# A change to a kernel

A Trainium2 kernel in raw Bass. Each change is traced through the code before it is run; then its result is given, and at the end why.

## The inputs

The reference program's inputs, by name, type and shape:

~~~text
x: float32 [6250, 256]
src: int32 [100000]
dst: int32 [100000]
edge_weight: float32 [100000]
L0_gnn_eps: float32 [1]
L0_gnn_W1: float32 [256, 256]
L0_gnn_b1: float32 [256]
L0_gnn_g1: float32 [256]
L0_gnn_be1: float32 [256]
L0_gnn_W2: float32 [256, 256]
L0_gnn_b2: float32 [256]
L0_gnn_g2: float32 [256]
L0_gnn_be2: float32 [256]
L0_ffn_Wr: float32 [256, 8]
L0_ffn_br: float32 [8]
L0_ffn_ln_g: float32 [8, 256]
L0_ffn_ln_b: float32 [8, 256]
L0_ffn_W1: float32 [8, 256, 1024]
L0_ffn_b1: float32 [8, 1024]
L0_ffn_W2: float32 [8, 1024, 256]
L0_ffn_b2: float32 [8, 256]
L1_gnn_c1_w1: float32 [256, 256]
L1_gnn_c1_b1: float32 [256]
L1_gnn_c1_w2: float32 [256, 256]
L1_gnn_c1_b2: float32 [256]
L1_gnn_c1_g: float32 [256]
L1_gnn_c1_b: float32 [256]
L1_gnn_bn1_g: float32 [256]
L1_gnn_bn1_b: float32 [256]
L1_gnn_c2_w1: float32 [256, 256]
L1_gnn_c2_b1: float32 [256]
L1_gnn_c2_w2: float32 [256, 256]
L1_gnn_c2_b2: float32 [256]
L1_gnn_c2_g: float32 [256]
L1_gnn_c2_b: float32 [256]
L1_gnn_bn2_g: float32 [256]
L1_gnn_bn2_b: float32 [256]
L1_ffn_sW1: float32 [256, 256]
L1_ffn_sb1: float32 [256]
L1_ffn_sW2: float32 [256, 128]
L1_ffn_sb2: float32 [128]
L1_ffn_sW3: float32 [128, 256]
L1_ffn_sb3: float32 [256]
L1_ffn_eW1: float32 [4, 256, 128]
L1_ffn_eb1: float32 [4, 128]
L1_ffn_eW2: float32 [4, 128, 64]
L1_ffn_eb2: float32 [4, 64]
L1_ffn_eW3: float32 [4, 64, 256]
L1_ffn_eb3: float32 [4, 256]
L1_ffn_gW: float32 [256, 4]
L1_ffn_gb: float32 [4]
~~~

## The kernel

This version passes the check below. Parts that the changes do not touch are left out, as marked.

~~~python
from contextlib import ExitStack
import numpy as np
import concourse.bass as bass
from concourse import mybir
F32 = mybir.dt.float32
I32 = mybir.dt.int32
I16 = mybir.dt.int16
BF16 = mybir.dt.bfloat16
ALU = mybir.AluOpType
ACT = mybir.ActivationFunctionType
AX = mybir.AxisListType
P = 128
N = 6250
D = 256
KD = D // P
NB = 50
FULL = N // P
REST = N - FULL * P
BLK = 2 * P
NJ = NB // 2
LAST = N - (NJ - 1) * BLK
EDGES = 100000
SRC, DST, WEIGHT = range(3)
EPT = 784
G = 4
NG = EPT // G
GE = G * P
GR = NG // 2
RING = 7
LEAD = 3
UN = 6
LR = RG = 3
COPIES = 3
MSG = LR * G * D
X_PART = 16
PROW = 6 * 2 * GE + 17 * D
SUM_ROWS = NB * P + P
ZERO = 17 * D
EPS = 1e-5
E8, H = 8, 1024
# ... lines 41 to 49 stand in the diff
CLAMPED = "node numbers are clamped to 0..N-1 before the ranges are made"
def take(eng, sem, n=1):
    eng.wait_ge(sem, n)
    eng.sem_inc(sem, -n)
def chain(eng, ins, sem):
    ins.then_inc(sem, 1)
    take(eng, sem)
# ... lines 57 to 61 left out
        def sb(what, shape, dt=F32):
            return ctx.enter_context(nc.sbuf_tensor(f"{tag}_{what}", shape, dt))
        def sem(what):
            used.append(nc.alloc_semaphore(f"{tag}_{what}"))
            return used[-1]
# ... lines 67 to 70 left out
def flat(t):
    return t[:].rearrange("p a b -> p (a b)")
def carve(area, start, shape):
    size = int(np.prod(shape))
    v = area[:, start:start + size]
    if len(shape) == 2:
        v = v.rearrange("p (a b) -> p a b", b=shape[1])
    if len(shape) == 3:
        v = v.rearrange("p (a b c) -> p a b c", b=shape[1], c=shape[2])
    return v
# ... lines 81 to 83 left out
def prepare(nc, c, a):
    def run(block, sb, sem):
# ... lines 86 to 91 left out
        at = 3 * size + ZERO
# ... lines 93 to 105 left out
        def load_x(eng, lo, hi, part):
            eng.dma_start(c.X[:, lo:hi, :], a["x"][lo * P:hi * P, :].rearrange("(t p) d -> p t d", p=P)).then_inc(c.x_in[part], 16)
        @block.sync
        def _(sp):
            full = EDGES // GE
# ... lines 111 to 113 left out
            for n, i in enumerate(order):
# ... lines 115 to 118 left out
                sp.dma_start(raw[i][even:full - GR, GE:2 * GE],
                             e[(GR + even) * GE:full * GE].rearrange("(r e) -> r e", e=GE)).then_inc(edges_in[i], 16)
                sp.dma_start(raw[i][full - GR:full - GR + 1, GE:GE + EDGES % GE],
                             e[full * GE:EDGES].rearrange("(r e) -> r e", r=1)).then_inc(edges_in[i], 16)
            sp.dma_start(c.eps[:], a["L0_gnn_eps"][None, :].to_broadcast([P, 1])).then_inc(c.eps_in, 16)
# ... lines 124 to 137 left out
        def _(act):
            act.wait_ge(zero_made, 1)
            act.copy(c.zeros, zero[:, 0:1].to_broadcast([P, ZERO])).then_inc(blank, 1)
            act.wait_ge(blank, 1)
            act.wait_ge(c.x_in[1], 16 * (X_PART // 4))
            for k in range(COPIES):
                act.dma_start(c.sum_dram[k].rearrange("(p n r) d -> p n (r d)", p=P, r=ZERO // D),
                              c.zeros[:, None, :].to_broadcast([P, SUM_ROWS * D // P // ZERO, ZERO])).then_inc(c.blanked[k], 16)
        @block.gpsimd
        def _(pool):
# ... lines 148 to 154 left out
            pool.affine_select(out=c.ident[:], in_=c.ident[:], compare_op=ALU.not_equal, fill=1.0,
                               base=0, pattern=[[-1, P]], channel_multiplier=1).then_inc(consts, 1)
            pool.affine_select(out=c.upper[:], in_=c.upper[:], compare_op=ALU.is_gt, fill=0.0,
                               base=0, pattern=[[1, P]], channel_multiplier=-1).then_inc(consts, 1)
# ... lines 159 to 167 left out
            for lo, hi in ((0, 96), (96, REST)):
                pool.dma_start(c.X[lo:hi, FULL, :], a["x"][FULL * P + lo:FULL * P + hi, :]).then_inc(c.x_in[3], 16)
# ... lines 170 to 184 left out
        def _(dve):
            tt, ts = dve.tensor_tensor, dve.tensor_scalar
# ... lines 187 to 189 left out
            dve.memset(c.X[:, FULL:NB, :], 0.0).then_inc(v, 1)
# ... lines 191 to 201 left out
            dve.tensor_reduce(range_f[:, :, 0], keys, AX.X, ALU.min).then_inc(v, 1)
            dve.tensor_reduce(range_f[:, :, 1], keys, AX.X, ALU.max).then_inc(v, 1)
# ... lines 204 to 210 left out
            for h in range(2):
                tt(range_rows.rearrange("k (h r w) -> k h r w", h=2, w=2)[:, h],
                   range_f[:, h, None, :].to_broadcast([GR, GR, 2]), c.ident[0:GR, 0:GR, None].to_broadcast([GR, GR, 2]), ALU.mult).then_inc(v, 1)
# ... lines 214 to 225 left out
            row_of, other = c.row_of, c.other
# ... lines 227 to 248 left out
def scattered_sum(nc, c, a):
# ... lines 250 to 252 left out
    def run(block, sb, sem):
        tf = flat(c.T)
        msg = carve(tf, 0, (LR * G, D))
        at = MSG + LR * GE // 2
# ... lines 257 to 263 left out
        goal, idx = sb("goal", [P, LR, G]), sb("idx", [P, LR, G], I32)
# ... lines 265 to 277 left out
        x_rows, x_cols, seven = sb("x_rows", [P, 2, D]), sb("x_cols", [P, 2 * KD, P]), c.ps[7]
# ... lines 279 to 309 left out
        def _(sp):
            def lane(i, h):
# ... lines 312 to 355 left out
        def _(act):
# ... lines 357 to 366 left out
            def now(i, h):
# ... lines 368 to 376 left out
                for q in range(2):
                    ins = act.activation(msg[:, r * G + q * 2:r * G + q * 2 + 2, :].rearrange("p j d -> p (j d)"), out[s][q][:], ACT.Copy)
# ... lines 379 to 454 left out
        def _(dve):
            tt, ts = dve.tensor_tensor, dve.tensor_scalar
            def lane_firsts(i, h):
                g, r = i * UN + h, h % LR
                lane = lanes_of(c, h)
                dve.wait_ge(c.lane_in[h], i * 16 + 16)
                take(dve, same_free[r])
                for j in range(G):
                    ins = dve.scalar_tensor_tensor(same[r][:, j, :], lane[:, j * P:(j + 1) * P], c.edges[:, SRC, bass.ds(g * G + j, 1)],
# ... lines 464 to 469 left out
            def pick(g, s, key):
                take(dve, pick_free[s])
                for j in range(G):
                    ins = ts(picks[s][:, j, :], c.iota[:], key(j), c.edges[:, WEIGHT, bass.ds(g * G + j, 1)], ALU.is_equal, ALU.mult)
# ... lines 474 to 536 left out
def finish_stats(dve, act_go, act_done, c, v, at=slice(0, NB)):
    begin_stats(dve, act_go, c, v, at)
    finish_roots(dve, act_done, c, v, at)
def norm_block(act, c, out, j):
    for q in range(2):
        t = j * 2 + q
        ins = act.activation(out[:, q, :], tile_at(c.X, t), ACT.Identity,
# ... lines 544 to 551 left out
def segment_sum(nc, c, edges, take_from, add_to, ranges, next_slot, next_w):
    def run(block, sb, sem):
# ... lines 554 to 556 left out
        idx, edge = sb("idx", [P, RING, G], I32), sb("edge", [P, RING, 3, G])
# ... lines 558 to 580 left out
        def _(act):
# ... lines 582 to 585 left out
            def scale(q, h):
                act.wait_ge(landed[h], q * (16 * G) + 16 * G)
                for j in range(G):
                    m = msg[:, h * G + j, :]
                    ins = act.activation(m, m, ACT.Identity, scale=edge[:, h, WEIGHT, j:j + 1])
# ... lines 591 to 620 left out
        def _(dve):
            def matrices(h, skip, s):
                cols = c.iota[:][:, None, :].to_broadcast([P, G, P])
                keys = edge[:, h, add_to, :][:, :, None].to_broadcast([P, G, P])
                if skip is None:
                    ins = dve.tensor_tensor(hot[:, s], cols, keys, ALU.is_equal)
                else:
                    ins = dve.scalar_tensor_tensor(hot[:, s], cols, c.first[:, bass.ds(skip, 1)], keys, ALU.add, ALU.is_equal)
# ... lines 629 to 642 left out
            with dve.Fori(0, NG // RING) as q:
                last = None
                for h in range(RING):
# ... lines 646 to 649 left out
                    last = (h, *node_tiles(mybir.EngineType.DVE, q * RING + h))
# ... lines 651 to 677 left out
def pair(sem, name):
    return [sem(f"{name}{s}") for s in range(2)]
# ... lines 680 to 682 left out
    at = c.pat[name][0] + skip
# ... lines 684 to 689 left out
def store_cols(act, c, j, src, bias):
    for m in range(KD):
        ins = act.activation(c.T[:, m, bass.ds(j * BLK, BLK)], src[:, m * BLK:(m + 1) * BLK], ACT.Identity,
                             bias=bias[:, m:m + 1])
    return ins
def apply_affine(act, c, out, src, func):
    for m in range(KD):
        ins = act.activation(out[:, m, :], src[:, m, :], func, bias=c.affine[:, 1, m:m + 1], scale=c.affine[:, 0, m:m + 1])
# ... lines 698 to 704 left out
def stats_blocks(dve, c, stats, stored):
    def one(j, n):
        take(dve, stored)
        for m in range(KD):
            ins = dve.bn_stats(stats[:, m, bass.ds(j, 1), :].rearrange("p a s -> p (a s)"), c.T[:, m, bass.ds(j * BLK, n)])
# ... lines 710 to 723 left out
def summed_product(nc, c, w, w_ready, bias, gamma, beta):
# ... lines 725 to 727 left out
    def run(block, sb, sem):
# ... lines 729 to 740 left out
        def _(sp):
            def load(n):
                tiles = min(2 * CH, NB - n * 2 * CH)
                for k in range(COPIES):
                    sp.dma_start(part[n % RC][:, k, 0:tiles * D],
                                 c.sum_dram[k][0:NB * P, :].rearrange("(p t) d -> p (t d)", t=NB)[:, n * 2 * CH * D:(n * 2 * CH + tiles) * D]
                                 ).then_inc(part_in[n % RC], 16)
# ... lines 748 to 774 left out
        def _(pe):
            def turn_sum(j):
                s, last = j % 2, part_of(j)[:, COPIES - 1, :]
# ... lines 778 to 856 left out
def norm_product(nc, c, w, w_ready, bias, gamma, beta):
    def run(block, sb, sem):
# ... lines 859 to 877 left out
        def _(dve):
            stat = stats_blocks(dve, c, stats, stored)
            def store(j, s, n=BLK):
                take(dve, prod[s])
                for m in range(KD):
                    ins = dve.tensor_scalar(c.T[:, m, bass.ds(j * BLK, BLK)], out[s][:, m * BLK:(m + 1) * BLK],
# ... lines 884 to 914 left out
def norm_to_rows(nc, c):
    def run(block, sb, sem):
# ... lines 917 to 919 left out
        ready, free, turned, v = pair(sem, "ready"), pair(sem, "free"), pair(sem, "turned"), sem("v")
        col_free, lg_ready, list_ready, list_free = (pair(sem, n) for n in ("col_free", "lg_ready", "list_ready", "list_free"))
# ... lines 922 to 979 left out
def message_rows(nc, c, w, w_ready, b_dram, from_x):
    def run(block, sb, sem):
        bias = sb("bias", [P, D])
        col = [sb(f"col{s}", [P, KD, BLK]) for s in range(2)]
        row = [sb(f"row{s}", [P, 2, D]) for s in range(2)]
        rows = c.A
        turn, out = c.ps[0:2], c.ps[2:4]
        w_in, v, go, done, kept, stored = (sem(n) for n in ("w_in", "v", "go", "done", "kept", "stored"))
        h_out, stats_ready, row_free = sem("h_out"), sem("stats_ready"), pair(sem, "row_free")
        row_ready, turned, col_ready, col_free = (pair(sem, n) for n in ("row_ready", "turned", "col_ready", "col_free"))
        prod, out_free, added = pair(sem, "prod"), pair(sem, "out_free"), sem("added")
        @block.sync
        def _(sp):
            sp.dma_start(bias[:], b_dram[None, :].to_broadcast([P, D])).then_inc(w_in, 16)
            sp.wait_ge(w_in, 16)
            with sp.Fori(0, NJ) as j:
                take(sp, stored)
                sp.dma_start(c.h_dram[bass.ds(j * BLK, BLK), :].rearrange("(t p) d -> p t d", p=P),
                             rows[:, bass.ds(j * 2, 2), :]).then_inc(h_out, 16)
# ... lines 999 to 1035 left out
        def _(dve):
# ... lines 1037 to 1041 left out
            def add(j, s):
                take(dve, prod[s])
                dve.sem_inc(col_free[s], 1)
                for q in range(2):
                    dve.tensor_tensor(tile_at(rows, j * 2 + q), out[s][:, q * D:(q + 1) * D], bias[:], ALU.add).then_inc(kept, 1)
# ... lines 1047 to 1053 left out
            if from_x:
                finish_stats(dve, go, done, c, v)
                for s in range(2):
                    dve.sem_inc(row_free[s], 1)
                dve.sem_inc(stats_ready, 1)
                ahead(dve, copy, add)
            else:
                blocks(dve, add)
# ... lines 1062 to 1069 stand in the diff
    def run(block, sb, sem):
        ne = E8
        work = flat(c.T)
        n3 = NB * ne
        logit, prob, eid, cand, pick1, pick2 = (carve(work, i * n3, (NB, ne)) for i in range(6))
        small = [carve(work, 6 * n3 + i * NB, (NB,)) for i in range(12)]
        top, total, p1, p2, first = small[:5]
        tot, cum, cum2, pos = (carve(work, 3600 + i * n3, (NB, ne)) for i in range(4))
# ... lines 1078 to 1081 left out
        hot_slot = [carve(flat(c.T), 6400 + r * HB * (P + COLS), (HB, P)) for r in range(HR)]
        hot_tile = [carve(flat(c.T), 6400 + r * HB * (P + COLS) + HB * P, (HB, COLS)) for r in range(HR)]
        idx = sb("idx", [P, NB, 2])
        idx_i, lane, column, value = (sb(n, [P, NB, 2], dt) for n, dt in (("idx_i", I32), ("lane", F32), ("column", F32), ("value", F32)))
        slots = sb("slots", [P, COLS])
        lane_i, full, over = (sb(n, sh, dt) for n, sh, dt in (("lane_i", [P, NB, 2], I32), ("full", [P, COLS], F32), ("over", [P, COLS], F32)))
# ... lines 1088 to 1110 stand in the diff
                      allow_small_or_imprecise_dtypes=True).then_inc(iota_done, 1)
            pool.iota(tiles[:], pattern=[[1, COLS]], base=0, channel_multiplier=0,
# ... lines 1113 to 1119 stand in the diff
        def _(act):
            root(act, go, done, c.rstd)
            root(act, go, done, scale2)
            take(act, exp_go)
            act.activation(prob, logit, ACT.Exp).then_inc(exp_done, 1)
            act.wait_ge(scale2_ready, 1)
            for t in range(NB):
                ins = act.activation(c.A[:, t, :], c.X[:, t, :], ACT.Identity,
                                     bias=shift2[:, t:t + 1], scale=scale2[:, t:t + 1])
                if t % XC == XC - 1:
                    ins.then_inc(x_ready, 1)
# ... lines 1131 to 1147 left out
        def _(dve):
            tt, ts = dve.tensor_tensor, dve.tensor_scalar
# ... lines 1150 to 1155 left out
            ts(scale2[:], scale2[:], EPS, None, ALU.add).then_inc(go, 1)
# ... lines 1157 to 1165 left out
            dve.sem_inc(scale2_ready, 1)
            dve.wait_ge(iota_done, 4)
            chain(dve, dve.tensor_reduce(top, logit, AX.X, ALU.max), v)
            tt(logit, logit, bcast(top, ne), ALU.subtract).then_inc(exp_go, 1)
# ... lines 1170 to 1173 left out
            def choose(pick, p):
                chain(dve, dve.tensor_reduce(p, prob, AX.X, ALU.max), v)
                chain(dve, tt(cand, prob, bcast(p, ne), ALU.is_equal), v)
                chain(dve, dve.scalar_tensor_tensor(cand, cand, -BIG, eid, ALU.mult, ALU.add), v)
                chain(dve, dve.tensor_reduce(first, cand, AX.X, ALU.min), v)
                chain(dve, tt(pick, cand, bcast(first, ne), ALU.is_equal), v)
            choose(pick1, p1)
            chain(dve, dve.scalar_tensor_tensor(prob, pick1, -2.0, prob, ALU.mult, ALU.add), v)
            choose(pick2, p2)
            chain(dve, tt(total, p1, p2, ALU.add), v)
# ... lines 1184 to 1189 stand in the diff
            chain(dve, tt(pick2, pick2, bcast(real, ne), ALU.mult), v)
            tt(cand, pick1, pick2, ALU.add).then_inc(rank_go, 1)
            take(dve, rank_done)
            chain(dve, dve.tensor_copy(tot.rearrange("p t e -> p (t e)"), c.ps[5][:, 0:n3]), v)
            chain(dve, dve.tensor_copy(cum, tot), v)
# ... lines 1195 to 1214 left out
            chain(dve, tt(pos, pos, base[:, None, :].to_broadcast([P, NB, E8]), ALU.add), v)
            for i, pick in enumerate((pick1, pick2)):
                chain(dve, tt(pick, pick, pos, ALU.mult), v)
                chain(dve, dve.tensor_reduce(idx[:, :, i], pick, AX.X, ALU.add), v)
            both = lambda t: t[:].rearrange("p t i -> p (t i)")
            chain(dve, dve.tensor_copy(idx_i[:], idx[:]), v)
            ts(lane_i[:], idx_i[:], P - 1, None, ALU.bitwise_and).then_inc(v, 1)
            ts(idx_i[:], idx_i[:], P.bit_length() - 1, None, ALU.logical_shift_right).then_inc(v, 1)
            take(dve, v, 2)
            dve.tensor_copy(lane[:], lane_i[:]).then_inc(v, 1)
# ... lines 1225 to 1231 stand in the diff
            chain(dve, ts(column[:], column[:], -1.0, None, ALU.add), v)
            for q in range(n2 // HB):
                r, at = q % HR, slice(q * HB, (q + 1) * HB)
                if q >= HR:
                    take(dve, hot_free[r])
                tt(hot_slot[r], c.iota[:][:, None, :].to_broadcast([P, HB, P]), bcast(both(lane)[:, at], P), ALU.is_equal)
                for u in range(HB):
                    n = q * HB + u
                    ins = ts(hot_tile[r][:, u, :], tiles[:], both(column)[:, n:n + 1], both(value)[:, n:n + 1], ALU.is_equal, ALU.mult)
                ins.then_inc(hot_ready[r], 1)
            chain(dve, ts(tmp_t[:], tiles[:, 0:MT], end[:, 0:1], None, ALU.is_ge), v)
            for e in range(1, E8 - 1):
                chain(dve, dve.scalar_tensor_tensor(tmp_t[:], tiles[:, 0:MT], end[:, e:e + 1], tmp_t[:], ALU.is_ge, ALU.add), v)
            chain(dve, dve.tensor_copy(c.tile_expert[:], tmp_t[:]), v)
# ... lines 1246 to 1257 stand in the diff
    LOADS = 4 * 16
    last_step = lambda eng: eng.value_load(c.last_step[0:1, 0:1], min_val=STEPS_MIN - 1, max_val=MT // SLOTS - 1)
    def run(block, sb, sem):
        tf, af = flat(c.T), flat(c.A)
        WW = KD * H
        places = [(tf, 0), (tf, 2 * WW), (af, 0), (af, 2 * WW)]
# ... lines 1264 to 1270 stand in the diff
        xe = carve(rest, 3 * SLOTS * D, (KD, TOK))
        par = [carve(rest, 3 * SLOTS * D + KD * TOK + s * (2 * KD + KH), (2 * KD + KH,)) for s in range(SLOTS)]
        turn, ph, py = c.ps[0], c.ps[1:3], c.ps[3:5]
        slots = lambda name: [sem(f"{name}{s}") for s in range(SLOTS)]
        slot_in, y_done, y_free, y_out = (slots(n) for n in ("slot_in", "y_done", "y_free", "y_out"))
        rows_in, in_ready, weights_free = (slots(n) for n in ("rows_in", "in_ready", "weights_free"))
        ring_in, ring_out = (sb(n, [P, SLOTS, 2], I32) for n in ("ring_in", "ring_out"))
# ... lines 1278 to 1280 left out
        def _(sp):
            def load(i, s):
                e = sp.value_load(c.tile_expert[0:1, bass.ds(i, 1)], min_val=0, max_val=E8 - 1)
                one = lambda t: t[bass.ds(e, 1)]
                sp.dma_start(w1[s], one(a["L0_ffn_W1"]).rearrange("e (k p) h -> p (e k) h", p=P)).then_inc(slot_in[s], 16)
                sp.dma_start(w2[s], one(a["L0_ffn_W2"]).rearrange("e (k p) d -> p (e k) d", p=P)).then_inc(slot_in[s], 16)
                sp.dma_start(par[s], one(c.expert_dram).rearrange("e p w -> p (e w)")).then_inc(slot_in[s], 16)
                sp.dma_start(b2[s], one(a["L0_ffn_b2"]).to_broadcast([P, D])).then_inc(slot_in[s], 16)
            for s in range(SLOTS):
                load(s, s)
            load_w(sp, c, 0, a["L1_gnn_c1_w1"])
            load_w(sp, c, 1, a["L1_gnn_c1_w2"])
            with sp.Fori(1, last_step(sp) + 1) as q:
                for s in range(SLOTS):
                    take(sp, weights_free[s])
# ... lines 1296 to 1324 stand in the diff
                for s in range(SLOTS):
                    for k in range(KH):
                        take(act, h_ready)
                        if k == 0:
                            act.wait_ge(slot_in[s], q * LOADS + LOADS)
                        act.activation(hid[:, k, :], ph[k % 2][:, 0:TOK], ACT.Gelu,
                                       bias=par[s][:, 2 * KD + k:2 * KD + k + 1]).then_inc(g_ready, 1)
        @block.tensor
        def _(pe):
            def turn_x(q, s):
                pe.wait_ge(rows_in[s], q * 32 + 32)
                turn_to_cols(pe, c, xs[s], turn).then_inc(turned, 1)
            def body(q, s, more=True):
# ... lines 1338 to 1349 left out
                for k in range(KH):
                    if k >= KH - 2:
                        take(pe, g_ready)
                    for t in range(2):
                        mm = pe.matmul(py[t][:, 0:D], hid[:, k, t * P:(t + 1) * P], w2[s][:, k, :],
                                       start=(k == 0), stop=(k == KH - 1))
                mm.then_inc(y_sum, 1)
            turn_x(0, 0)
            last = last_step(pe)
            with pe.Fori(0, last) as q:
                for s in range(SLOTS):
                    body(q, s)
            for s in range(SLOTS):
                body(last, s, more=(s < SLOTS - 1))
        @block.vector
        def _(dve):
# ... lines 1366 to 1375 stand in the diff
            def result(q, s, more=True):
                take(dve, y_sum)
                if more:
                    index_in((q + 1) * SLOTS + s, s)
                take(dve, y_free[s])
                dve.tensor_copy(ring_out[:, s, :], c.out_idx[:, bass.ds((q * SLOTS + s) * 2, 2)]).then_inc(v, 1)
                for t in range(2):
                    dve.tensor_tensor(ys[s][:, t, :], py[t][:, 0:D], b2[s], ALU.add).then_inc(v, 1)
                take(dve, v, 3)
# ... lines 1385 to 1390 stand in the diff
            dve.sem_inc(y_read, 1)
            for s in range(SLOTS):
                dve.sem_inc(y_free[s], 1)
            scale(0, 0)
            last = last_step(dve)
            with dve.Fori(0, last) as q:
                for s in range(SLOTS):
                    scale(q + (s + 1) // SLOTS, (s + 1) % SLOTS)
                    result(q, s)
            for s in range(SLOTS):
                if s + 1 < SLOTS:
                    scale(last, s + 1)
                result(last, s, more=False)
# ... lines 1404 to 1436 stand in the diff
                             c.A[:, j * 2:j * 2 + 2, :]).then_inc(h_out, 16)
            sp.wait_ge(h_out, 16 * NJ)
        @block.gpsimd
        def _(pool):
            tt, ts = pool.tensor_tensor, pool.tensor_scalar
            for n in range(3):
                ts(mask[:, n:n + 1], c.node[:, 0:1], float(n * 32), None, ALU.is_equal).then_inc(made, 1)
            pool.memset(one[:], 1.0).then_inc(made, 1)
            take(pool, made, 4)
            pool.wait_ge(b_in, 16)
            chain(pool, pool.tensor_copy(third[:], bias[:]), made)
            tt(left[:], bias[:], third[:], ALU.subtract).then_inc(made, 1)
            ts(part[:], third[:], mask[:, 0:1], None, ALU.mult).then_inc(made, 1)
            take(pool, made, 2)
            chain(pool, pool.tensor_copy(third[:], left[:]), made)
            tt(left[:], left[:], third[:], ALU.subtract).then_inc(made, 1)
            ts(bias[:], third[:], mask[:, 1:2], None, ALU.mult).then_inc(made, 1)
            take(pool, made, 2)
            tt(part[:], part[:], bias[:], ALU.add).then_inc(made, 1)
            ts(left[:], left[:], mask[:, 2:3], None, ALU.mult).then_inc(made, 1)
# ... lines 1457 to 1461 left out
        def _(act):
            def normed(j):
                s = j % 2
                for n, (lo, hi) in enumerate(PARTS):
                    if lo == j * 2:
                        root(act, go, done, c.rstd[:, lo:hi])
                        act.wait_ge(stats_ready[n], 1)
# ... lines 1469 to 1478 left out
            def relu(j):
# ... lines 1480 to 1482 left out
                act.activation(c.A[:, j * 2:j * 2 + 2, :].rearrange("p t d -> p (t d)"), out[s][:], ACT.Relu).then_inc(stored, 1)
# ... lines 1484 to 1517 left out
        @block.vector
        def _(dve):
            def close(n):
                lo, hi = PARTS[n]
# ... lines 1522 to 1544 stand in the diff
def mlp_weights(c, a):
    af = flat(c.A)
    sw1, sw2, sw3 = carve(af, 0, (KD, D)), carve(af, 512, (KD, SH2)), carve(af, 768, (D,))
    ew1 = carve(af, 1024, (EN, KD, EH1))
    ew2, ew3 = carve(af, 2048, (EN, EH2)), carve(af, 2304, (EP, D))
# ... lines 1550 to 1556 left out
TAIL_PARTS = ((0, 4), (4, 9), (9, 15), (15, 23), (23, NJ))
POINTS = ("A", "B", "E", "C", "D")
def tail_slot(p, i):
    blocks_of = lambda n: range(*TAIL_PARTS[n]) if n < len(TAIL_PARTS) else range(0)
    slots = range(len(blocks_of(p)) - 1)
# ... lines 1562 to 1565 left out
def last_rows_and_mlp(nc, c, a, out_dram):
    ne, W = EN, 2 * max(hi - lo for lo, hi in TAIL_PARTS)
    def run(block, sb, sem):
# ... lines 1569 to 1588 left out
        residual_ready, sum_free, cols_ready, cols_free = (pair(sem, n) for n in ("residual_ready", "sum_free", "cols_ready", "cols_free"))
        turned, six_free, res_ready = sem("turned"), sem("six_free"), sem("res_ready")
        go, done, normed = sem("go"), sem("done"), sem("normed")
        row_ready, row_free = pair(sem, "row_ready"), pair(sem, "row_free")
        back, x_ready = pair(sem, "back"), pair(sem, "x_ready")
# ... lines 1594 to 1601 left out
        last = len(TAIL_PARTS) - 1
        @block.sync
        def _(sp):
            sp.dma_start(wr[:], a["L1_ffn_gW"].rearrange("(k p) n -> p k n", p=P)).then_inc(w_in, 16)
            sp.dma_start(br[:], a["L1_ffn_gb"][None, :].to_broadcast([P, ne])).then_inc(w_in, 16)
            for view, source in loads:
                sp.dma_start(view, source).then_inc(mlp_in, 16)
            for e in range(EN):
                sp.dma_start(bias3[e], a["L1_ffn_eb3"][e:e + 1, :].to_broadcast([P, D])).then_inc(bias_in, 16)
            sp.dma_start(bias3[EN], a["L1_ffn_sb3"][None, :].to_broadcast([P, D])).then_inc(bias_in, 16)
            for j in range(NJ - 1):
                sp.wait_ge(stored, j + 1)
                sp.dma_start(out_dram[j * BLK:(j + 1) * BLK, :].rearrange("(t p) d -> p t d", p=P),
                             c.X[:, j * 2:j * 2 + 2, :]).then_inc(written, 16)
            sp.wait_ge(stored, NJ)
            for lo, hi in ((0, 96), (96, REST)):
                sp.dma_start(out_dram[FULL * P + lo:FULL * P + hi, :], c.X[lo:hi, FULL, :]).then_inc(written, 16)
# ... lines 1619 to 1622 left out
        def _(pool):
            pool.iota(eid, pattern=[[0, W], [1, ne]], base=0, channel_multiplier=0,
                      allow_small_or_imprecise_dtypes=True).then_inc(made, 1)
            def normalise(blocks):
                for b in blocks:
# ... lines 1628 to 1632 left out
                    for q in range(2):
                        t = b * 2 + q
                        ins = pool.tensor_scalar(row[b % 2][:, q, :], c.X[:, t, :], c.rstd[:, t:t + 1], c.shift[:, t:t + 1],
                                                 ALU.mult, ALU.add)
                    ins.then_inc(row_ready[b % 2], 1)
# ... lines 1638 to 1653 left out
        def _(act):
# ... lines 1655 to 1665 left out
            def step(kind, b):
                if kind == "turn":
                    take(act, back[b % 2])
                    act.sem_inc(row_free[b % 2], 1)
                    act.copy(cols_block(c, b), turn_at(b)[:].rearrange("p (k n) -> p k n", k=KD)).then_inc(x_ready[b % 2], 1)
# ... lines 1671 to 1683 left out
            def upper():
# ... lines 1685 to 1688 left out
                for i in range(EN):
                    ins = act.activation(e1[:, i, :], up[1 + i // 2][:, i % 2 * BLK:(i % 2 + 1) * BLK], ACT.Relu, bias=e[:, i:i + 1])
                ins.then_inc(up_done, 1)
            def lower():
# ... lines 1693 to 1696 left out
                act.activation(h2, low[0][:, 0:BLK], ACT.Relu, bias=b).then_inc(low_done, 1)
            def spread_gates(j):
# ... lines 1699 to 1701 left out
                act.copy(gate_rows.rearrange("p q (e h) -> p q e h", h=EH2),
                         c.gate[:, j * 2:j * 2 + 2, 0:ne][:, :, :, None].to_broadcast([P, 2, ne, EH2])).then_inc(gate_spread, 1)
# ... lines 1704 to 1734 left out
                    step(*steps("A"))
# ... lines 1736 to 1743 left out
                    step(*steps("D"))
# ... lines 1745 to 1845 left out
                    step(*steps("A"))
# ... lines 1847 to 1856 left out
                    step(*steps("D"))
        @block.vector
        def _(dve):
# ... lines 1860 to 1889 left out
            def maxima(p):
# ... lines 1891 to 1894 left out
                tt(prob[:, 0:w, :], here, bcast(top[:, 0:w], ne), ALU.subtract).then_inc(exp_go, 1)
            def choices(p):
# ... lines 1897 to 1911 left out
                tt(q1[:, 0:w], p1[:, 0:w], p1[:, 0:w], ALU.subtract).then_inc(v_dve, 1)
                tt(q2[:, 0:w], p2[:, 0:w], p1[:, 0:w], ALU.subtract).then_inc(v_dve, 1)
# ... lines 1914 to 1979 left out
                    step(*steps("D"))
# ... lines 1981 to 1985 left out
def build(nc, a, out_dram):
    c = Chip()
    c.pat = {}
    at = 0
    for name, rows in (("L0_gnn_b1", 2), ("L0_gnn_g1", 2), ("L0_gnn_be1", 2), ("L0_gnn_b2", 2), ("L0_gnn_g2", 2),
# ... lines 1991 to 1994 left out
        c.pat[name] = (at, rows)
        at += rows
    assert at <= P
    for name, at, rows in (("L0_ffn_ln_g", P, KD * E8), ("L0_ffn_ln_b", P + KD * E8, KD * E8),
# ... lines 1999 to 2006 stand in the diff
    with ExitStack() as ctx:
        def sb(name, shape, dt=F32):
            return ctx.enter_context(nc.sbuf_tensor(name, shape, dt))
        c.X, c.A = sb("X", [P, NB, D]), sb("A", [P, NB, D])
        c.T = sb("T", [P, KD, NB * P])
        c.iota, c.first = sb("iota", [P, P]), sb("first", [P, NB])
# ... lines 2013 to 2018 left out
        c.row_of, c.other = flat(c.A)[:, 0:EPT], flat(c.A)[:, EPT:2 * EPT]
        c.not_after, c.blank = sb("not_after", [P, P]), sb("blank", [P, 32], BF16)
        c.zeros = flat(c.A)[:, 6 * GE:6 * GE + ZERO]
        c.prow = carve(flat(c.A), PROW, (2, P))
        c.x_in, c.eps_in = [nc.alloc_semaphore(f"x_in{i}") for i in range(4)], nc.alloc_semaphore("eps_in")
        c.par_in = nc.alloc_semaphore("par_in")
        c.lane_in = [nc.alloc_semaphore(f"lane_in{h}") for h in range(UN)]
        c.blanked = [nc.alloc_semaphore(f"blanked{k}") for k in range(COPIES)]
# ... lines 2027 to 2032 stand in the diff
        c.w_in = [nc.alloc_semaphore(f"w_in{i}") for i in range(2)]
        c.ps = [ctx.enter_context(nc.psum_tensor(f"bank{i}", [P, 512], F32)) for i in range(8)]
        col = lambda name: pcols(c, name)
        prepare(nc, c, a)
# ... lines 2037 to 2056 left out
    for name, value in inputs.items():
# ... lines 2058 to 2064 left out
~~~

## The check

Each version is built for the chip and then run in the instruction-level simulator with its race detector on. The run must end, and the outputs must be finite and agree with the reference within bounds. A version can fail by a data race, a semaphore race, a deadlock, NaN or inf, wrong values, a read of memory that it has not written, or a refusal by the build. The simulator fills memory that was never written with NaN and refuses most reads of bytes that still belong to an earlier tile.

## Change 1, to the kernel above

~~~diff
--- before.py
+++ after.py
@@ -41,9 +41,10 @@
 KH = H // P
 TOK = 256
 MT = (2 * N - E8) // TOK + E8
-SPARE = MT * TOK
+SPARE = P
 TOKEN_ROWS = NB * P
-COLS = SPARE // P
+WIDE_ROW = D + 4
+COLS = MT * TOK // P
 SLOTS_FFN = 4
 STEPS_MIN = -(-2 * N // (TOK * SLOTS_FFN))
 BIG = 1e4
@@ -1062,8 +1063,8 @@
     stage(nc, run, "message_rows")
 def bcast(ap, n):
     return ap[:, :, None].to_broadcast([ap.shape[0], ap.shape[1], n])
-def token_rows(c, k):
-    return c.y2_dram[SPARE + k * TOKEN_ROWS:SPARE + (k + 1) * TOKEN_ROWS, :]
+def token_rows(c):
+    return c.x_dram[SPARE:SPARE + TOKEN_ROWS, :].rearrange("(p t) d -> p (t d)", t=NB)
 def router(nc, c):
     HB, HR = 5, 3
     XC = 10
@@ -1088,23 +1089,23 @@
         row_of, old_mean = sb("row_of", [P, NB]), sb("old_mean", [P, NB])
         scale2, shift2 = (sb(n, [P, NB]) for n in ("scale2", "shift2"))
         hot_ready, hot_free, listed = ([sem(f"{n}{r}") for r in range(HR)] for n in ("hot_ready", "hot_free", "listed"))
-        scale2_ready, x_ready, x_out = sem("scale2_ready"), sem("x_ready"), sem("x_out")
+        scale2_ready, x_ready, x_out, gates_ready = (sem(n) for n in ("scale2_ready", "x_ready", "x_out", "gates_ready"))
         end, endi = sb("end", [P, E8]), sb("endi", [P, E8], I32)
         base, end_last = sb("base", [P, E8]), sb("end_last", [P, 1])
         tiles = sb("tiles", [P, COLS])
         tmp_t = sb("tmp_t", [P, MT])
         @block.sync
         def _(sp):
-            tokens = c.xn_dram.rearrange("(p t) d -> p (t d)", t=NB)
+            sp.dma_start(token_rows(c), flat(c.X)).then_inc(x_out, 16)
+            sp.dma_start(c.x_dram[0:SPARE, :], c.X[:, 0, :]).then_inc(x_out, 16)
+            tokens = c.xn_dram.rearrange("(p t) d -> p t d", t=NB)
             for q in range(NB // XC):
                 sp.wait_ge(x_ready, q + 1)
-                at = slice(q * XC * D, (q + 1) * XC * D)
-                sp.dma_start(tokens[:, at], flat(c.A)[:, at]).then_inc(x_out, 16)
-            for k in range(2):
-                y = token_rows(c, k).rearrange("(p t) d -> p t d", t=NB)
-                sp.dma_start(y[REST:P, FULL:NB, :], c.A[REST:P, FULL:NB, :]).then_inc(x_out, 16)
-                sp.dma_start(y[0:REST, FULL + 1, :], c.A[0:REST, FULL + 1, :]).then_inc(x_out, 16)
-            sp.wait_ge(x_out, 16 * (NB // XC + 4))
+                at = slice(q * XC, (q + 1) * XC)
+                sp.dma_start(tokens[:, at, 0:D], c.A[:, at, :]).then_inc(x_out, 16)
+            sp.wait_ge(gates_ready, 1)
+            sp.dma_start(tokens[:, :, D:D + 2], c.pick[:]).then_inc(x_out, 16)
+            sp.wait_ge(x_out, 16 * (NB // XC + 3))
         @block.gpsimd
         def _(pool):
             pool.iota(eid, pattern=[[0, NB], [1, ne]], base=0, channel_multiplier=0,
@@ -1113,7 +1114,7 @@
                       allow_small_or_imprecise_dtypes=True).then_inc(iota_done, 1)
             pool.iota(row_of[:], pattern=[[1, NB]], base=SPARE, channel_multiplier=NB,
                       allow_small_or_imprecise_dtypes=True).then_inc(iota_done, 1)
-            pool.iota(slots[:], pattern=[[P, COLS]], base=0, channel_multiplier=1,
+            pool.iota(slots[:], pattern=[[0, COLS]], base=0, channel_multiplier=1,
                       allow_small_or_imprecise_dtypes=True).then_inc(iota_done, 1)
             pool.wait_ge(iota_done, 4)
         @block.scalar
@@ -1184,6 +1185,8 @@
             chain(dve, dve.reciprocal(total, total), v)
             chain(dve, tt(c.pick[:, :, 0], p1, total, ALU.mult), v)
             chain(dve, tt(c.pick[:, :, 1], p2, total, ALU.mult), v)
+            chain(dve, tt(c.pick[:, :, 1], c.pick[:, :, 1], c.pick[:, :, 0], ALU.subtract), v)
+            dve.sem_inc(gates_ready, 1)
             real = small[7]
             chain(dve, ts(real, c.node[:], float(N), None, ALU.is_lt), v)
             chain(dve, tt(pick1, pick1, bcast(real, ne), ALU.mult), v)
@@ -1225,7 +1228,7 @@
             dve.tensor_copy(column[:], idx_i[:]).then_inc(v, 1)
             take(dve, v, 2)
             for i in range(2):
-                dve.scalar_tensor_tensor(value[:, :, i], row_of[:], float(i * TOKEN_ROWS), idx[:, :, i],
+                dve.scalar_tensor_tensor(value[:, :, i], row_of[:], float(i * TOKEN_ROWS), lane[:, :, i],
                                          ALU.add, ALU.subtract).then_inc(v, 1)
                 dve.scalar_tensor_tensor(column[:, :, i], column[:, :, i], 1.0, real, ALU.add, ALU.mult).then_inc(v, 1)
             take(dve, v, 4)
@@ -1246,12 +1249,12 @@
             for r in range(HR):
                 take(dve, listed[r])
             chain(dve, dve.scalar_tensor_tensor(full[:], c.ps[6][:, 0:COLS], 0.25, slots[:], ALU.add, ALU.add), v)
+            chain(dve, ts(c.rank[:], full[:], float(SPARE + TOKEN_ROWS), None, ALU.is_ge), v)
+            chain(dve, dve.scalar_tensor_tensor(full[:], c.rank[:], -float(TOKEN_ROWS), full[:], ALU.mult, ALU.add), v)
             dve.tensor_copy(c.out_idx[:], full[:]).then_inc(v, 1)
-            ts(over[:], full[:], float(SPARE + TOKEN_ROWS), -float(TOKEN_ROWS), ALU.is_ge, ALU.mult).then_inc(v, 1)
+            ts(over[:], full[:], -float(SPARE), 0.0, ALU.add, ALU.max).then_inc(v, 1)
             take(dve, v, 2)
-            chain(dve, ts(full[:], full[:], -float(SPARE), 0.0, ALU.add, ALU.max), v)
-            chain(dve, tt(full[:], full[:], over[:], ALU.add), v)
-            chain(dve, dve.tensor_copy(c.in_idx[:], full[:]), v)
+            chain(dve, dve.tensor_copy(c.in_idx[:], over[:]), v)
     stage(nc, run, "router")
 def expert_ffn(nc, c, a):
     SLOTS = SLOTS_FFN
@@ -1264,7 +1267,8 @@
         w1 = [carve(area, o, (KD, H)) for area, o in places]
         w2 = [carve(area, o + WW, (KH, D)) for area, o in places]
         hid = carve(tf, 4 * WW, (KH, TOK))
-        xs = [carve(tf, 4 * WW + KH * TOK + s * 2 * D, (2, D)) for s in range(SLOTS)]
+        xs = [carve(tf, 4 * WW + KH * TOK + s * 2 * WIDE_ROW, (2, WIDE_ROW)) for s in range(SLOTS)]
+        gate = sb("gate", [P, SLOTS, 2])
         rest = af[:, 4 * WW:]
         ys = [carve(rest, s * 2 * D, (2, D)) for s in range(SLOTS)]
         b2 = [carve(rest, (2 * SLOTS + s) * D, (D,)) for s in range(SLOTS)]
@@ -1296,29 +1300,33 @@
                     load(q * SLOTS + s, s)
         @block.gpsimd
         def _(pool):
-            def gather(s):
+            def gather(s, t):
+                pool.indirect_dma_start(xs[s][:, t, :], None, c.xn_dram,
+                                        bass.IndirectOffsetOnAxis(ap=ring_in[:, s, t:t + 1], axis=0)).then_inc(rows_in[s], 16)
+            def scatter(s, t):
+                pool.indirect_dma_start(c.x_dram, bass.IndirectOffsetOnAxis(ap=ring_out[:, s, t:t + 1], axis=0),
+                                        ys[s][:, t, :], None, compute_op=ALU.add).then_inc(y_out[s], 16)
+            for s in range(SLOTS):
                 take(pool, in_ready[s])
                 for t in range(2):
-                    pool.indirect_dma_start(xs[s][:, t, :], None, c.xn_dram,
-                                            bass.IndirectOffsetOnAxis(ap=ring_in[:, s, t:t + 1], axis=0)).then_inc(rows_in[s], 16)
-            def scatter(s):
-                take(pool, y_done[s])
-                for t in range(2):
-                    pool.indirect_dma_start(c.y2_dram, bass.IndirectOffsetOnAxis(ap=ring_out[:, s, t:t + 1], axis=0),
-                                            ys[s][:, t, :], None).then_inc(y_out[s], 16)
-            for s in range(SLOTS):
-                gather(s)
+                    gather(s, t)
             last = last_step(pool)
             with pool.Fori(0, last) as q:
                 for s in range(SLOTS):
-                    scatter(s)
-                    gather(s)
+                    take(pool, y_done[s])
+                    scatter(s, 0)
+                    take(pool, in_ready[s])
+                    gather(s, 0)
+                    pool.wait_ge(y_out[s], q * 32 + 16)
+                    scatter(s, 1)
+                    gather(s, 1)
                     pool.wait_ge(y_out[s], q * 32 + 32)
                     pool.sem_inc(y_free[s], 1)
             for s in range(SLOTS):
-                scatter(s)
-            for s in range(SLOTS):
-                pool.wait_ge(y_out[s], last * 32 + 32)
+                take(pool, y_done[s])
+                for t in range(2):
+                    scatter(s, t)
+                    pool.wait_ge(y_out[s], last * 32 + 16 * (t + 1))
         @block.scalar
         def _(act):
             with act.Fori(0, last_step(act) + 1) as q:
@@ -1366,10 +1374,13 @@
             def scale(q, s):
                 dve.wait_ge(slot_in[s], q * LOADS + LOADS)
                 take(dve, turned)
+                for t in range(2):
+                    dve.scalar_tensor_tensor(gate[:, s, t:t + 1], xs[s][:, t, D + 1:D + 2], c.rank[:, bass.ds((q * SLOTS + s) * 2 + t, 1)],
+                                             xs[s][:, t, D:D + 1], ALU.mult, ALU.add).then_inc(v, 1)
                 for k in range(KD):
                     dve.tensor_scalar(xe[:, k, :], turn[:, k * TOK:(k + 1) * TOK], par[s][:, k:k + 1],
                                       par[s][:, KD + k:KD + k + 1], ALU.mult, ALU.add).then_inc(v, 1)
-                take(dve, v, 2)
+                take(dve, v, 4)
                 dve.sem_inc(xe_ready, 1)
             def index_in(i, s):
                 dve.tensor_copy(ring_in[:, s, :], c.in_idx[:, bass.ds(i * 2, 2)]).then_inc(in_ready[s], 1)
@@ -1385,6 +1396,9 @@
                 if more:
                     dve.sem_inc(weights_free[s], 1)
                 dve.sem_inc(y_read, 1)
+                for t in range(2):
+                    dve.tensor_scalar(ys[s][:, t, :], ys[s][:, t, :], gate[:, s, t:t + 1], None, ALU.mult).then_inc(v, 1)
+                take(dve, v, 2)
                 dve.sem_inc(y_done[s], 1)
             for s in range(SLOTS):
                 index_in(s, s)
@@ -1404,33 +1418,24 @@
     stage(nc, run, "expert_ffn")
 def combine_message(nc, c, w, w_ready, b_dram):
     PARTS = ((0, 6), (6, 16), (16, 26), (26, 38), (38, 50))
-    WIDE = 12
     def run(block, sb, sem):
         bias, one = sb("bias", [P, D]), sb("one", [P, P], BF16)
         pieces, left, third, part = sb("pieces", [P, 2, D], BF16), sb("left", [P, D]), sb("third", [P, D], BF16), sb("part", [P, D])
         mask = sb("mask", [P, 3])
-        y = [carve(flat(c.T), r * 2 * WIDE * D, (2, WIDE * D)) for r in range(2)]
         col = [sb(f"col{s}", [P, KD, BLK]) for s in range(2)]
         row = [sb(f"row{s}", [P, 2, D]) for s in range(2)]
         turn, out = c.ps[0:2], c.ps[2:4]
         b_in, v, go, done, stored, h_out = (sem(n) for n in ("b_in", "v", "go", "done", "stored", "h_out"))
-        y_in, y_free, stats_ready = pair(sem, "y_in"), pair(sem, "y_free"), [sem(f"stats_ready{n}") for n in range(len(PARTS))]
+        rows_in, stats_ready = ([sem(f"{w}{n}") for n in range(len(PARTS))] for w in ("rows_in", "stats_ready"))
         row_ready, turned, col_ready, row_free, col_free = (pair(sem, n) for n in ("row_ready", "turned", "col_ready", "row_free", "col_free"))
         prod, out_free, one_made = pair(sem, "prod"), pair(sem, "out_free"), sem("one_made")
         made = sem("made")
         @block.sync
         def _(sp):
-            def load(n):
-                lo, hi = PARTS[n]
-                for k in range(2):
-                    rows = token_rows(c, k).rearrange("(p t) d -> p (t d)", t=NB)
-                    sp.dma_start(y[n % 2][:, k, 0:(hi - lo) * D], rows[:, lo * D:hi * D]).then_inc(y_in[n % 2], 16)
-            load(0)
-            load(1)
-            sp.dma_start(bias[:], b_dram[None, :].to_broadcast([P, D])).then_inc(b_in, 16)
-            for n in range(2, len(PARTS)):
-                take(sp, y_free[n % 2])
-                load(n)
+            for n, (lo, hi) in enumerate(PARTS):
+                sp.dma_start(flat(c.X)[:, lo * D:hi * D], token_rows(c)[:, lo * D:hi * D]).then_inc(rows_in[n], 16)
+                if n == 1:
+                    sp.dma_start(bias[:], b_dram[None, :].to_broadcast([P, D])).then_inc(b_in, 16)
             for j in range(NJ):
                 take(sp, stored)
                 sp.dma_start(c.h_dram[j * BLK:(j + 1) * BLK, :].rearrange("(t p) d -> p t d", p=P),
@@ -1522,23 +1527,15 @@
                 finish_roots(dve, done, c, v, slice(lo, hi))
                 dve.sem_inc(stats_ready[n], 1)
             for n, (lo, hi) in enumerate(PARTS):
-                r = n % 2
-                take(dve, y_in[r], 32)
-                for k in range(2):
-                    for t in range(lo, hi):
-                        ins = dve.scalar_tensor_tensor(c.X[:, t, :], y[r][:, k, (t - lo) * D:(t - lo + 1) * D], c.pick[:, t, k:k + 1],
-                                                       c.X[:, t, :], ALU.mult, ALU.add)
-                    chain(dve, ins, v)
-                    if k == 0 and n >= 2:
-                        close(n - 1)
-                dve.sem_inc(y_free[r], 1)
+                dve.wait_ge(rows_in[n], 16)
                 for t in range(lo, hi):
                     stat_tile(dve, c, t)
+                    if t == lo + 2 and n >= 1:
+                        close(n - 1)
                 dve.drain().then_inc(v, 1)
                 take(dve, v)
                 begin_stats(dve, go, c, v, slice(lo, hi))
-                if n == 0 or n == len(PARTS) - 1:
-                    close(n)
+            close(len(PARTS) - 1)
     stage(nc, run, "combine_message")
 SH2, EN, EH1, EH2 = 128, 4, 128, 64
 EP = EN // 2
@@ -1999,8 +1996,8 @@
                            ("L0_ffn_b1", P + 2 * KD * E8, KH * E8)):
         c.pat[name] = (at, rows)
     c.h_dram = nc.dram_tensor("h_rows", (NB * P, D), F32).ap()
-    c.xn_dram = nc.dram_tensor("xn_rows", (TOKEN_ROWS, D), F32).ap()
-    c.y2_dram = nc.dram_tensor("y2_rows", (SPARE + 2 * TOKEN_ROWS, D), F32).ap()
+    c.xn_dram = nc.dram_tensor("xn_rows", (TOKEN_ROWS, WIDE_ROW), F32).ap()
+    c.x_dram = nc.dram_tensor("x_rows", (SPARE + TOKEN_ROWS, D), F32).ap()
     c.sum_dram = [nc.dram_tensor(f"node_sums{k}", (SUM_ROWS, D), F32).ap() for k in range(COPIES)]
     c.src_dram = nc.dram_tensor("src_lanes", (NG * GE,), I16).ap()
     c.expert_dram = nc.dram_tensor("expert_cols", (E8, P, 2 * KD + KH), F32).ap()
@@ -2027,6 +2024,7 @@
         c.gate, c.pick = sb("gate", [P, NB, 5]), sb("pick", [P, NB, 2])
         c.last_step = sb("last_step", [P, 1], I32)
         c.in_idx, c.out_idx, c.tile_expert = sb("in_idx", [P, COLS], I32), sb("out_idx", [P, COLS], I32), sb("tile_expert", [P, MT], I32)
+        c.rank = sb("rank", [P, COLS])
         c.router_w, c.router_b, c.x_router = sb("router_w", [P, KD, E8]), sb("router_b", [P, E8]), sb("x_router", [P, NB, E8])
         c.router_in = nc.alloc_semaphore("router_in")
         c.w = [sb(f"w{i}", [P, KD, D]) for i in range(2)]
~~~

### Trace

**1. Hunks.**
- Constants: SPARE becomes 128, WIDE_ROW is 260, and COLS is MT*TOK//P.
- `token_rows(c)` is now one view of `c.x_dram`.
- Router sync: X is stored to x_dram, the spare rows are filled, A goes to columns 0..255 of xn_dram and `c.pick` to columns 256..257. New semaphore `gates_ready`.
- Router iota: `slots` holds the lane only. `value` subtracts `lane`. `c.rank`, `out_idx` and `in_idx` are derived anew. `c.pick[:,:,1]` becomes a difference.
- FFN: `xs` is wider, `gate` is new, and the scatter becomes an accumulate whose two halves are separated by waits. `scale` and `result` gain vector work.
- Combine: `y`, `y_in`, `y_free` go. Five `rows_in` semaphores load X. `close` moves.
- DRAM tensors are reshaped; `c.rank` is added.

**2. Sizes.** MT = 12492//256 + 8 = 56, so COLS = 112, as before. In T, `hid` spans 8192..10239. `xs` starts at 10240, takes 4*520 = 2080 and ends at 12320, below 12800. `c.rank` costs 448 bytes and `gate` 32 bytes per partition; the unseen allocations prevent a total.

**3. Index arithmetic.** `row_of` = 128 + 50p + t, which matches the `(p t)` layout of `token_rows` after the 128 spare rows. `value` = row_of + i*6400 - lane. The PE puts it at partition `lane`, and `slots` adds the partition back, so `full` = row + i*6400 + 0.25. The greatest rank-0 value is 6527.25 and the least rank-1 value is 6528.25. The threshold 128 + 6400 = 6528 separates them. Rank times -6400 then folds both onto rows 128..6527. An empty slot holds p + 0.25, so its output row is p, and `max(full-128, 0)` gives input row 0. All indices stay in bounds, and the values are exact in fp32. `lane` was completed by the `take(dve, v, 2)` before the `value` loop.

**4. Repeated destinations.** The Trainium skill's DMA page says duplicate rows in one accumulating scatter lose additions. One scatter covers a single 128-slot column of one expert. The two picks of a token name different experts, and the empty slots name different p. Thus no row repeats within a DMA.

**5. Accumulates against each other.** A token's two contributions are in different scatters, which that page says must be separated by the completion semaphore. At q=0, s=0: scatter half 0, gather half 0, wait y_out[0] >= 16, scatter half 1, wait >= 32, and only then s=1. At q=5 the waits are 176 and 192. The tail waits `last*32+16` and `last*32+32` for each slot. Never are two scatters in flight, so the full count is unambiguous. The last loop scatter is also drained before the tail begins.

**6. Can the pool loop stall?** `take(pool, in_ready[s])` follows `y_done`. In `result`, `index_in` precedes `y_done`, so the token is already present. `y_free[s]` starts at one and is replenished after both scatters. The tail needs no in_ready, matching `more=False`. No cycle forms.

**7. Overwriting xs and gate.** The new reads of `xs[s][:, t, D]` and `D+1` follow `take(dve, turned)`, which PE gives after `rows_in[s]` reaches q*32+32. They complete at `take(dve, v, 4)`: two gate operations plus two KD operations. `index_in` for the next gather comes later in `result(q,s)`. For s=3 the vector engine runs scale(q+1,0) before result(q,3). That rewrites gate[0], already consumed in result(q,0). Gate operands are [P,1] in SBUF. The rank column reaches (13*4+3)*2+1 = 111, inside 112.

**8. In-place gating.** ys is written by the adds and drained by `take(dve, v, 3)`. It is then multiplied and drained by `take(dve, v, 2)` before y_done. b2 and py were already read, so their earlier release is sound. The value is pick0 for rank 0 and pick0 + (pick1 - pick0) for rank 1: correct.

**9. Router stores.** Five x stores, two X stores and one pick store make eight, and the wait is 16*(5+3). `c.pick` is final: `gates_ready` follows the chained subtraction. x_dram, spare rows included, is written before any accumulate. The printed router only reads X. The gate columns and the x columns of a row are disjoint.

**10. Are all gathered bytes written?** The gather takes `xs[s][:, t, :]`, 260 elements, from whole rows of `c.xn_dram`. The stores fill columns 0..255 and 256..257. Columns 258 and 259 have no printed writer. The copy therefore carries eight bytes of fill per row into xs columns 258..259. Does a consumer touch them? The gate reads only 256 and 257. `turn_to_cols` is left out; its turn bank has room for KD*TOK = 512 columns, consistent with 256 features only. Arithmetic is hence clean on the printed lines. A simulator that objects to NaN in a plain copy would object here, and this stays a genuine doubt. The care taken to fill the spare rows, whose sums nobody reads, makes it weightier.

**11. Combine.** Each part waits its own rows_in at 16, then takes its statistics. close(0) falls at t=8, close(1) at t=18, close(2) at t=28, close(3) at t=40, and close(4) after the loop. Each close precedes the next begin_stats, so go and done alternate. ACT needs stats_ready[0] to normalise part 0 and then reaches root(1), while DVE waits in close(1). No printed ACT step before root(1) needs later DVE work. ACT's X reads are ordered through stats_ready[n], issued after the DVE wait on rows_in[n]. `stat_tile` is left out, so what it writes cannot be checked. T is no longer used for y, and the removed takes of y_free go with their increments. The generator's `w` does not leak over the parameter.

**12. Weighing.** Indices, duplicate rows, serialized accumulates and semaphore totals all agree. The riskiest new accumulate is the second pick onto the same row, closed by `pool.wait_ge(y_out[s], q * 32 + 32)`. What remains open is the padding in columns 258..259, copied but apparently never computed on. A plain copy of unused bytes is more likely to be tolerated, so a narrow pass is forecast, with an unwritten read as the main alternative.

Verdict before the run: it passes the check (chance of passing: 57 in 100).

### Result

The version produced NaN or inf.

~~~text
NonfiniteError: xn_rows has 256 nan elements, 0.7692307692307693% of the runs that the gather moves
~~~

## Trying a fix

Step 10 found it: the 256 NaN elements of `xn_rows` are columns 258 and 259 across 128 gathered rows, 256/(128*260) = 0.769%. The repair must leave no unwritten column in a row; narrowing `WIDE_ROW` resizes the tensor and `xs` together.

~~~diff
--- before.py
+++ after.py
@@ -44,5 +44,5 @@
 SPARE = P
 TOKEN_ROWS = NB * P
-WIDE_ROW = D + 4
+WIDE_ROW = D + 2
 COLS = MT * TOK // P
 SLOTS_FFN = 4
~~~

Each row of `xn_rows` now holds 258 elements, all written: 256 from `c.A` and two from `c.pick`. The `xs` tiles shrink with it and end at 12304 in `c.T`, so no space is added and no wait changes. A left-out line could rely on 260 columns, though that is unlikely. The larger risk is a second fault in the accumulating scatter or in the moved `close` calls, which the first failure would have hidden. Chance of passing: 84 in 100.

The patched version passed the check.

The pass confirms that the two unwritten columns were the fault, and that no second fault the check can see lay behind it in the scatter or the `close` calls. The patched version was not run on a chip. The patch cures the fault: stored and gathered widths are both 258. It adds no order and gives up only the padding. The worry about left-out lines needing 260 columns did not come true.

## Why change 1 failed

The rule comes from the message: NaN in the runs that a gather moves is an error, even if nothing computes on it. Before the change `c.xn_dram` had D columns and the stores from `c.A` filled them all, so a whole-row gather moved only written bytes.

On a chip (not run) the two columns would carry leftover HBM bytes. The printed readers of the extra columns use only `D:D + 1` and `D + 1:D + 2`. `turn_to_cols` is left out, but its result is read as KD * TOK = 512 columns, which 256 features fill. So likely only the checker objects.

The trace in hindsight. Step 10 found the place. It left an objection to the copy itself as "a genuine doubt", and step 12 assumed that "A plain copy of unused bytes is more likely to be tolerated". Nothing supported that.

The check as stated fails a version for NaN or inf and for a read of memory it has not written, and its simulator fills such memory with NaN. The gather reads those bytes from DRAM. Setting `c.xn_dram` with `(TOKEN_ROWS, WIDE_ROW)` beside the stores gives 260 against 258, which settles the case before the run. The forecast should have been a failure, as NaN or as an unwritten read.

The index arithmetic in step 3, the store count of eight in step 9 and the waits of 176 and 192 in step 5 recount correctly, and the patched version passed with all of them unchanged.

To carry over. When an indirect DMA gathers whole DRAM rows, compare the gathered width with the columns that the stores fill. Under this check, unused padding must be written or left out of the transfer.
